# A change to a kernel

A Trainium2 kernel in raw Bass. Each change is traced through the code before it is run; then its result is given, and at the end why.

## The inputs

From the reference program:

~~~python
kernel_name = 'mk_gnn_ffn_d2_gnn_r16_0528b3'
~~~

The reference program's inputs, by name, type and shape:

~~~text
x: float32 [3125, 256]
src: int32 [50000]
dst: int32 [50000]
edge_type_16: int32 [50000]
edge_weight1: float32 [50000, 1]
L0_gnn_weight: float32 [16, 256, 256]
L0_ffn_gate_w: float32 [256, 16]
L0_ffn_gate_b: float32 [16]
L0_ffn_w1: float32 [16, 256, 512]
L0_ffn_w2: float32 [16, 256, 512]
L0_ffn_w3: float32 [16, 512, 256]
L1_gnn_W1: float32 [256, 256]
L1_gnn_a_src1: float32 [8, 32]
L1_gnn_a_dst1: float32 [8, 32]
L1_gnn_b1: float32 [256]
L1_gnn_W2: float32 [256, 256]
L1_gnn_a_src2: float32 [8, 32]
L1_gnn_a_dst2: float32 [8, 32]
L1_gnn_b2: float32 [256]
L1_ffn_sW1: float32 [256, 256]
L1_ffn_sb1: float32 [256]
L1_ffn_sW2: float32 [256, 128]
L1_ffn_sb2: float32 [128]
L1_ffn_sW3: float32 [128, 256]
L1_ffn_sb3: float32 [256]
L1_ffn_eW1: float32 [4, 256, 128]
L1_ffn_eb1: float32 [4, 128]
L1_ffn_eW2: float32 [4, 128, 64]
L1_ffn_eb2: float32 [4, 64]
L1_ffn_eW3: float32 [4, 64, 256]
L1_ffn_eb3: float32 [4, 256]
L1_ffn_gW: float32 [256, 4]
L1_ffn_gb: float32 [4]
~~~

## The kernel

This version passes the check below. Parts that the changes do not touch are left out, as marked.

~~~python
from contextlib import ExitStack
import concourse.bass as bass
from concourse import mybir
F32 = mybir.dt.float32
BF16 = mybir.dt.bfloat16
I32 = mybir.dt.int32
U32 = mybir.dt.uint32
ALU = mybir.AluOpType
ACT = mybir.ActivationFunctionType
AX = mybir.AxisListType.X
P = 128
N = 3125
NT = 25
NP = NT * P
E = 50000
EW = 2 * P
ET = 196
S = 224
NS = NT + 1
D = 256
R = 16
BIG = 1.0e30
CH = 8
CC = 2 * CH
NG4 = 4
NCH = S // CH
HW = 33
MSG = 8 * HW
ROW = MSG + 8
HID = 512
MT = (2 * NP + R * (P - 1)) // P
class Engine:
    def __init__(self, sem):
        self.sem = sem
        self.n = 0
        self.ops = []
    def put(self, fn, *args, after=(), sig=True, late=False, **kw):
        if sig:
            self.n += 1
        self.ops.append((fn, args, kw, tuple(after), (self.sem, 1) if sig else None, late))
        return (self.sem, self.n)
    def dma(self, fn, stream, *args, after=(), **kw):
        stream.n += 16
        self.ops.append((fn, args, kw, tuple(after), (stream.sem, 16), False))
        return (stream.sem, stream.n)
    def last(self):
        return (self.sem, self.n)
    def play(self, eng):
        seen = {}
        for fn, args, kw, after, inc, late in self.ops:
# ... lines 51 to 65 left out
    def __init__(self, sem):
        self.sem = sem
        self.n = 0
    def done(self):
        return (self.sem, self.n)
def build(nc, a, out):
    with ExitStack() as ctx:
        def sb(name, shape, dt=F32):
            return ctx.enter_context(nc.sbuf_tensor(name, shape, dt))
        def stream(name):
            return Stream(ctx.enter_context(nc.semaphore(name)))
        PE, DVE, AC, PL, SP = (Engine(ctx.enter_context(nc.semaphore("s_" + n)))
                               for n in ("pe", "dve", "act", "pool", "sp"))
        vec, act, ten, pool, sync = nc.vector, nc.scalar, nc.tensor, nc.gpsimd, nc.sync
        PS = ctx.enter_context(nc.psum_tensor("banks", [P, 8, 512], F32))
        B = [PS[:, i, :] for i in range(8)]
        XG = nc.dram_tensor("xg", [MT * P, D], F32, kind="Internal").ap()
        YG = nc.dram_tensor("yg", [MT * P, D], F32, kind="Internal").ap()
        TR = nc.dram_tensor("tr", [NP * R, D], F32, kind="Internal").ap()
        HT = [nc.dram_tensor(f"ht{i}", [NP, ROW], F32, kind="Internal").ap() for i in range(2)]
        SE = {k: nc.dram_tensor("se_" + k, [ET, EW], F32 if k == "nrm" else I32, kind="Internal").ap()
              for k in ("src", "dst", "rel", "nrm")}
        RD = nc.dram_tensor("rd", [S, EW], F32, kind="Internal").ap()
        DLD = nc.dram_tensor("dld", [S, EW], BF16, kind="Internal").ap()
        X = sb("X", [P, NS, D])
        XT = sb("XT", [P, 2, NP])
        ident = sb("ident", [P, P])
        iorow = sb("iorow", [P, P])
        iocol = sb("iocol", [P, 1])
        iorowb = sb("iorowb", [P, P], BF16)
        dlTb = sb("dlTb", [P, 512], BF16)
        epsc = sb("epsc", [P, 1])
        ioi = sb("ioi", [P, P], I32)
        idx1T = sb("idx1T", [P, 512], I32)
        srcT = sb("srcT", [P, 512], I32)
        nrmT = sb("nrmT", [P, 512])
        dlT = sb("dlT", [P, 512])
        laT = sb("laT", [P, 512])
# ... lines 104 to 107 left out
        xn = sb("xn", [P, 4, D])
        ARENA = 34050
        arena = sb("arena", [P, ARENA])
        top = [0]
        def take(n, shape=None, dt=F32):
            v = arena[:, top[0]:top[0] + n]
            top[0] += n
            assert top[0] <= ARENA, top[0]
            return v if dt == F32 else v.bitcast(dt)
# ... lines 117 to 119 left out
        def everyone():
            return [q.last() for q in (PE, DVE, AC, PL, SP)]
# ... lines 122 to 128 left out
        c4 = PL.put(pool.iota, ioi[:, 0:4], [[P, 4]], base=0, channel_multiplier=1, after=[k2])
        DVE.put(vec.tensor_copy, iorowb[:, :], iorow[:, :], after=[k1])
        k3 = DVE.put(vec.memset, epsc[:, :], 1e-5)
        xz = DVE.put(vec.memset, X[:, NT - 1:NS, :], 0.0)
        const = [c1, k1, k2, k3]
        x_main = SP.dma(sync.dma_start, s_x, X[:, 0:NT - 1, :],
                        a["x"][0:(NT - 1) * P, :].rearrange("(t p) d -> p t d", p=P))
        x_tail = SP.dma(sync.dma_start, s_x2, X[0:N - (NT - 1) * P, NT - 1, :], a["x"][(NT - 1) * P:N, :], after=[xz])
        free = [None] * 8
        def fr(b):
            return [free[b]] if free[b] else []
        def transpose_into_xt(i, src, ready, reuse):
            b = 6 + i % 2
            PE.put(ten.transpose, B[b][:, 0:P], src[:, 0:P], ident[:, :], after=[ready] + fr(b) + const, sig=False)
            t = PE.put(ten.transpose, B[b][:, P:2 * P], src[:, P:2 * P], ident[:, :])
            free[b] = AC.put(act.copy, XT[:, :, i * P:(i + 1) * P], B[b][:, 0:2 * P].rearrange("p (k c) -> p k c", k=2),
                             after=[t] + reuse)
            return t, free[b]
        xn_free = [None] * 4
        def layernorm(after, keep=None):
            reuse = [PE.last()]
            ag = None
            bs = [None] * 4
            for i in range(NT):
                st = DVE.put(vec.bn_stats, bns[:, i % 4, :], X[:, i, :], after=after + [t for t in [bs[i % 4]] if t])
                ag = bs[i % 4] = DVE.put(vec.bn_aggr, mv[:, i, :], bns[:, i % 4, :], after=[st])
            sq = AC.put(act.activation, rstd[:, :], mv[:, :, 1], ACT.Sqrt, bias=epsc[:, 0:1], after=[ag] + const)
            rc = DVE.put(vec.reciprocal, rstd[:, :], rstd[:, :], after=[sq])
            done = None
            for i in range(NT):
                w = [t for t in [xn_free[i % 4]] if t and keep is None]
                dst = xn[:, i % 4, :] if keep is None else keep[:, i, :]
                n = DVE.put(vec.tensor_scalar, dst, X[:, i, :], mv[:, i, 0:1], rstd[:, i:i + 1],
                            ALU.subtract, ALU.mult, after=[rc] + w)
                tp, done = transpose_into_xt(i, dst, n, reuse)
                if keep is None:
                    xn_free[i % 4] = tp
            return done
# ... lines 167 to 194 left out
        rest = E - full
# ... lines 196 to 270 left out
        q1 = DVE.put(vec.scalar_tensor_tensor, i1, rows["src"], float(R), rows["rel"], ALU.mult, ALU.add, after=[got])
        q2 = DVE.put(vec.tensor_copy, sf, rows["src"])
        for g in range(2):
            q3 = DVE.put(vec.tensor_scalar, dl[:, g, :], rows["dst"][:, g, :], d128[:, g:g + 1], None, ALU.subtract,
                         after=[d_ok])
# ... lines 276 to 281 left out
        tab = {}
        for n, (src, dst, ok) in enumerate(tabs):
            b = 2 + n % 4
            for g in range(4):
                mm = PE.put(ten.transpose, B[b][:, g * P:(g + 1) * P], src[:, g // 2, g % 2 * P:(g % 2 + 1) * P], ident[:, :],
                            after=[ok] + fr(b) + const)
            tab[n] = free[b] = DVE.put(vec.tensor_copy, dst[:, :].rearrange("p (g s a) -> p g a s", g=2, a=2),
                                       B[b].rearrange("p (g a s) -> p g a s", g=2, a=2), after=[mm])
        tab[5] = DVE.put(vec.tensor_copy, dlTb[:, :], dlT[:, :], after=[tab[3]])
        s_dl = stream("d_dl")
        for src, dst, ok in ((rr, RD, q6), (dlb, DLD, q4)):
            SP.dma(sync.dma_start, s_dl, dst[0:P, :], src[:, 0, :], after=[ok])
            SP.dma(sync.dma_start, s_dl, dst[P:S, :], src[0:S - P, 1, :])
        steps_ok = s_dl.done()
        def reg_bank(eng, name):
            return [[eng.alloc_register(f"{name}{k}_{i}") for i in range(CH)] for k in range(2)]
        class Offsets:
            def __init__(self, queue, eng, mult, most):
                self.q, self.eng, self.mult, self.most = queue, eng, mult, most
            def load(self, s0, after=()):
                bank = regs[self.q, self.mult == 8][(s0 // CH) % 2]
                self.q.put(self.eng.load, bank, doff[self.mult][0:1, s0:s0 + CH], sig=False, after=after)
            def at(self, s):
                r = regs[self.q, self.mult == 8][(s // CH) % 2][s % CH]
                return self.eng.snap(r, min_val=0, max_val=self.most)
        regs = {(DVE, False): reg_bank(vec, "rv"), (DVE, True): reg_bank(vec, "rm"), (PE, False): reg_bank(ten, "rp")}
        NG = 6
        Gr = take(NG * 2 * D).rearrange("p (n a d) -> p n a d", n=NG, a=2)
        OHr = take(NG * 2 * P).rearrange("p (n a d) -> p n a d", n=NG, a=2)
# ... lines 311 to 316 left out
        ready = [tab[0], tab[2], tab[3]] + tr_done
        def add_x(s, bank):
            def go():
                o = xf[:, bass.ds(xo.at(s), D)]
                return vec.tensor_tensor(o, o, bank[:, 0:D], ALU.add)
            return go
        LAG = 3
        for s in range(S + LAG):
            if s < S:
                n = s % NG
                w = [mmt[n]] if mmt[n] else []
                got = []
                for h in range(2):
# ... lines 330 to 346 left out
        quiet = everyone() + [x1]
        top[0] = base0
        XN = take(NT * D).rearrange("p (t d) -> p t d", t=NT)
# ... lines 350 to 366 left out
        A_ = take(NT * R)
# ... lines 368 to 380 left out
        NW = 3
# ... lines 382 to 389 left out
        YB = [take(2 * D).rearrange("p (k d) -> p k d", k=2) for _ in range(4)]
# ... lines 391 to 404 left out
        def softmax(x, w, tmp, after):
            v = DVE.put(vec.tensor_reduce, tmp[:, :, 0], x, AX, ALU.max, after=after)
            v = DVE.put(vec.tensor_tensor, x, x, tmp[:, :, 0:1].to_broadcast([P, NT, w]), ALU.subtract, after=[v])
            v = AC.put(act.activation, x, x, ACT.Exp, after=[v])
            v = DVE.put(vec.tensor_reduce, tmp[:, :, 0], x, AX, ALU.add, after=[v])
            v = DVE.put(vec.reciprocal, tmp[:, :, 1], tmp[:, :, 0], after=[v])
            return DVE.put(vec.tensor_tensor, x, x, tmp[:, :, 1:2].to_broadcast([P, NT, w]), ALU.mult, after=[v])
        def top2(x, after):
            v = None
            for i in range(NT):
                v = DVE.put(vec.max, m8[:, i, :], x[:, i, :], after=after)
            for i in range(NT):
                v = DVE.put(vec.max_index, i8[:, i, :], m8[:, i, :], x[:, i, :], after=[v])
            return DVE.put(vec.tensor_copy, i8f, i8, after=[v])
        def spread(w, wide, dst, tmp, after):
            io = iorow[:, 0:wide].rearrange("p (o r) -> p o r", o=1).to_broadcast([P, NT, wide])
            u = []
            for j, o in enumerate((dst, tmp)):
                v = DVE.put(vec.tensor_tensor, o, io, i8f[:, :, j:j + 1].to_broadcast([P, NT, wide]), ALU.is_equal, after=after)
                u.append(DVE.put(vec.tensor_tensor, o, o, w[:, :, j:j + 1].to_broadcast([P, NT, wide]), ALU.mult, after=[v]))
            return DVE.put(vec.tensor_tensor, dst, dst, tmp, ALU.add, after=u)
# ... lines 426 to 449 left out
        v2 = DVE.put(vec.tensor_tensor, inc, inc, totT, ALU.subtract, after=[v])
# ... lines 451 to 477 left out
        def weights(j, n, dst):
            def go():
                e = sync.snap(rsp[(j // 16) % 2][j % 16], min_val=0, max_val=R - 1)
                return sync.dma_start(dst.rearrange("p (o k) h -> p o k h", o=1), wv[n][:, bass.ds(e, 1), :, :])
            return go
        w_free = [None] * NW
        g_free = [None] * NW
        ew, xg = {}, {}
        def opt(t):
            return [t] if t else []
        def load_tile(j):
            b = j % NW
            if j % 16 == 0:
                SP.put(sync.load, rsp[(j // 16) % 2], eji[0:1, j:j + 16], sig=False, after=[ej_ok])
            for n, W in enumerate((W1, W2, W3)):
                ew[j] = SP.dma(weights(j, n, W[b]), s_ew[b], after=opt(w_free[b]) + [ej_ok] + quiet)
        def load_rows(j):
            b = j % NW
            xg[j] = SP.dma(sync.dma_start, s_xg[b], XGt[b], XG[j * P:(j + 1) * P, :], after=[sc] + opt(g_free[b]))
# ... lines 497 to 502 left out
        def turn(j):
            b, c = j % NW, j % 2
            for k in range(2):
                t = PE.put(ten.transpose, B[6 + c][:, k * P:(k + 1) * P], XGt[b][:, k * P:(k + 1) * P], ident[:, :],
                           after=[xg[j]] + fr(6 + c))
            g_free[b] = t
            xt_ok[j] = free[6 + c] = AC.put(act.copy, xTt[c], B[6 + c][:, 0:2 * P].rearrange("p (k c) -> p k c", k=2),
                                            after=[t] + opt(xt_free[c]) + quiet)
            if j + NW < MT:
                load_rows(j + NW)
        def up(j):
            b, c = j % NW, j % 2
            for bank, W in ((c, W1), (2 + c, W2)):
                for h in range(4):
                    for k in range(2):
                        mm = PE.put(ten.matmul, B[bank][:, h * P:(h + 1) * P], W[b][:, k, h * P:(h + 1) * P], xTt[c][:, k, :],
                                    start=(k == 0), stop=(k == 1), after=[ew[j], xt_ok[j]] + fr(bank), sig=(h == 3 and k == 1))
                if bank == c:
                    sl = free[bank] = AC.put(act.activation, sil[c], B[bank][:, :], ACT.Silu, after=[mm] + opt(sil_free[c]) + quiet)
            xt_free[c] = mm
            hid_ok[j] = free[2 + c] = sil_free[c] = DVE.put(vec.tensor_tensor, hid[c], sil[c], B[2 + c][:, :], ALU.mult,
                                                            after=[mm, sl] + opt(hid_free[c]))
        def down(j):
            b, c = j % NW, j % 2
            for h in range(4):
                mm = PE.put(ten.matmul, B[4 + c][:, 0:D], hid[c][:, h * P:(h + 1) * P], W3[b][:, h, :],
                            start=(h == 0), stop=(h == 3), after=[hid_ok[j]] + fr(4 + c), sig=(h == 3))
            hid_free[c] = w_free[b] = mm
            y = free[4 + c] = DVE.put(vec.tensor_copy, yst[c], B[4 + c][:, 0:D], after=[mm] + opt(y_free[c]))
            y_free[c] = AC.dma(act.dma_start, s_yg[c], YG[j * P:(j + 1) * P, :], yst[c], after=[y])
            if j + NW < MT:
                load_tile(j + NW)
# ... lines 535 to 553 left out
                                     ALU.mult, ALU.add, after=[v])
        xt = layernorm([DVE.last()])
        top[0] = base0
        rep = [dlT[0:8 * CH, i * EW:(i + 1) * EW] for i in range(2)]
        AS, SC = xn[:, 0, 0:P], xn[0:8 * CH, 1, :]
        SM, EE, VV = (xn[:, 2, 0:P], xn[:, 3, 0:P], nrmT[:, 0:8 * CH])
        SM, EE, VV = (v.rearrange("p (s c) -> p s c", c=8) for v in (SM, EE, VV))
        EX = [nrmT[:, (1 + i) * P:(2 + i) * P].rearrange("p (s c) -> p s c", c=8) for i in range(2)]
        ACC = take(NS * MSG)
        acc3 = ACC.rearrange("p (n c) -> p n c", c=HW)
        wx = take(2 * 272).rearrange("p (k c) -> p k c", k=2)
        bb = take(D)
        tad = take(NS * 8)
        M = take(NS * 8)
        ln_ = take(NS * 8)
        Mo = take(8)
        lo_ = take(8)
        fc = take(8)
        ft = take(NS * 8)
        TB = take(NS * 24, dt=BF16)
        TB3 = TB.rearrange("p (n c) -> p n c", c=48)
        tmid = take(NS * 8)
        Gall = take(NG4 * CC * ROW)
        G = [Gall[:, i * CC * ROW:(i + 1) * CC * ROW].rearrange("p (s c) -> p s c", c=ROW) for i in range(NG4)]
        xtf = XT[:, :, :].rearrange("p k n -> p (k n)")
        OH = [xtf[:, i * CC * P:(i + 1) * CC * P].rearrange("p (s c) -> p s c", c=P) for i in range(2)]
        OT = [xtf[:, (4 + i) * CC * P // 2:(5 + i) * CC * P // 2].bitcast(BF16) for i in range(2)]
# ... lines 581 to 584 left out
        SB = take(CC * 13, dt=BF16).rearrange("p (s c) -> p s c", c=26)
        OHb = [take(CC * P // 2, dt=BF16).rearrange("p (s c) -> p s c", c=P) for _ in range(2)]
        vp = take(CH)
        O = Gall[:, 0:5 * D].rearrange("p (t c) -> p t c", c=D)
# ... lines 589 to 593 left out
        s_gp = stream("d_gp")
        quiet = everyone() + [xt]
        mo_ = Offsets(DVE, vec, 8, (NS - 1) * 8)
        ao_ = Offsets(DVE, vec, MSG, (NS - 1) * MSG)
        to_ = Offsets(PE, ten, 48, (NS - 1) * 48)
        def keep_m(s):
            return lambda: vec.tensor_copy(Mo, M[:, bass.ds(mo_.at(s), 8)])
        def old_m(s):
            return lambda: vec.tensor_tensor(lo_, Mo, tad[:, bass.ds(mo_.at(s), 8)], ALU.add)
        def drop_m(s):
            return lambda: vec.tensor_tensor(fc, lo_, ln_[:, bass.ds(mo_.at(s), 8)], ALU.subtract)
        def rescale(s):
            def go():
                o = ACC[:, bass.ds(ao_.at(s), MSG)].rearrange("p (h c) -> p h c", c=HW)
                return vec.tensor_tensor(o, o, fc.rearrange("p (h o) -> p h o", o=1).to_broadcast([P, 8, HW]), ALU.mult)
            return go
        def max_m(s, j):
            def go():
                o = M[:, bass.ds(mo_.at(s), 8)]
                return vec.tensor_tensor(o, o, VV[:, j, :], ALU.max)
            return go
        def add_acc(s, bank):
            def go():
                o = ACC[:, bass.ds(ao_.at(s), MSG)]
                return vec.tensor_tensor(o, o, bank[:, 0:MSG], ALU.add)
            return go
        def expand(c, j, b):
            def go():
                t = TB[:, bass.ds(to_.at(c * CH + j // 2), 48)]
                return ten.matmul(B[4 + j // 8][:, 48 * (j % 8):48 * (j % 8) + 48], OT[b][:, j * P:(j + 1) * P], t,
                                  start=True, stop=True)
            return go
        def leaky(dst, src, after):
            return DVE.put(vec.scalar_tensor_tensor, dst, src, 0.2, src, ALU.mult, ALU.max, after=after)
        def gat(layer, xt, quiet):
# ... lines 629 to 636 left out
            for k in range(2):
                for n in range(2):
                    v = DVE.put(vec.tensor_tensor, wtmp, wx[:, k, 0:D], avb[:, n, :], ALU.mult,
                                after=[p_in] + ([v] if v else quiet))
                    v = DVE.put(vec.tensor_reduce, wx[:, k, D + 8 * n:D + 8 * n + 8],
                                wtmp.rearrange("p (h c) -> p h c", h=8), AX, ALU.add, after=[v])
            wx_ok = v
            z1 = DVE.put(vec.memset, tad[:, NT * 8:NS * 8], 0.0, after=quiet)
            z2 = DVE.put(vec.memset, hst, 1.0, after=quiet)
            DVE.put(vec.memset, ACC, 0.0)
            minit = DVE.put(vec.memset, M, -BIG)
            hfree = [None] * 4
            ad_ok = None
            for i in range(NT):
                b = i % 4
# ... lines 652 to 657 left out
                cp = AC.put(act.copy, hst[:, b, MSG:ROW], B[b][:, D:D + 8])
                ad_ok = free[b] = AC.put(act.copy, tad[:, i * 8:(i + 1) * 8], B[b][:, D + 8:D + 16], after=[z1])
                hfree[b] = SP.dma(sync.dma_start, s_ht[b], HT[layer][i * P:(i + 1) * P, :], hst[:, b, :], after=[cp])
            ht_ok = [s.done() for s in s_ht]
            ad3 = tad.rearrange("p (n h) -> p n h", h=8)
            tok = {}
            def thirds(dst, c, step, src, rest, after):
                v = DVE.put(vec.tensor_copy, dst[:, :, c:c + 8], src, after=after)
                yield
                v = DVE.put(vec.tensor_tensor, rest, src, dst[:, :, c:c + 8], ALU.subtract, after=[v])
                yield
                v = DVE.put(vec.tensor_copy, dst[:, :, c + step:c + step + 8], rest, after=[v])
                yield
                v = DVE.put(vec.tensor_tensor, rest, rest, dst[:, :, c + step:c + step + 8], ALU.subtract, after=[v])
                yield
                tok["sp" if dst is TB3 else "sb"] = DVE.put(vec.tensor_copy, dst[:, :, c + 2 * step:c + 2 * step + 8], rest, after=[v])
                yield
            def split(src, c, after):
                return thirds(TB3, c, 16, src.rearrange("p (n h) -> p n h", h=8), tmid.rearrange("p (n h) -> p n h", h=8), after)
            for _ in split(tad, 0, [ad_ok]):
                pass
            sp_ad = tok["sp"]
            slots = [[None] * CC for _ in range(NG4)]
            ot_free, rep_free, oh_free = [None] * 2, [None] * 2, [None] * 2
            g_in, ot_in, rep_in, oh_ok, ob_ok, ot_ok, w_ok = {}, {}, {}, {}, {}, {}, {}
            last_max = [minit]
            last_add = [minit]
            def gathers(c):
                b = c % NG4
                for j in range(CC):
                    s = c * CC + j
                    w = opt(slots[b][j // 4 * 4 + 3]) + ht_ok + quiet
                    g_in[c] = PL.dma(pool.indirect_dma_start, s_gat[b], G[b][:, j, :], None, HT[layer],
                                     bass.IndirectOffsetOnAxis(ap=srcT[:, s:s + 1], axis=0), after=w)
            def fetch(c):
                b = c % 2
                rep_in[c] = SP.dma(sync.dma_start, s_rep[b], rep[b],
                                   RD[c * CH:(c + 1) * CH, :].rearrange("s (o c) -> s o c", o=1).to_broadcast([CH, 8, EW]),
                                   after=opt(rep_free[b]) + quiet + [steps_ok])
                ot_in[c] = SP.dma(sync.dma_start, s_ot[b], OT[b],
                                  DLD[c * CH:(c + 1) * CH, :].rearrange("s c -> (s c)").rearrange("(o n) -> o n", o=1)
                                  .to_broadcast([P, CC * P]), after=opt(ot_free[b]) + ht_ok)
            def turn_scores(c):
                cp = DVE.put(vec.tensor_copy, AS.rearrange("p (a s h) -> p s a h", a=2, h=8),
                             G[c % NG4][:, :, MSG:ROW].rearrange("p (s a) h -> p s a h", a=2), after=[g_in[c]])
                for n in range(2):
                    tok["t"] = PE.put(ten.transpose, B[7][0:8 * CH, n * P:(n + 1) * P], AS[:, n * 8 * CH:(n + 1) * 8 * CH],
                                      ident[:, :], after=[cp] + fr(7))
                yield
            def masks(c):
                b = c % 2
                for q in range(0, CC, 4):
                    ob_ok[c] = DVE.put(vec.tensor_tensor, OHb[b][:, q:q + 4, :],
                                       dlTb[:, c * CC + q:c * CC + q + 4].rearrange("p (s o) -> p s o", o=1)
                                       .to_broadcast([P, 4, P]),
                                       iorowb[:, :].rearrange("p (o c) -> p o c", o=1).to_broadcast([P, 4, P]), ALU.is_equal,
                                       after=quiet + opt(oh_ok.get(c - 2)))
                    yield
                ot_ok[c] = DVE.put(vec.tensor_scalar, OT[b], OT[b], iocol[:, 0:1], None, ALU.is_equal, after=[ot_in[c]])
                yield
            def widen(c):
                b = c % 2
                oh_ok[c] = AC.put(act.copy, OH[b], OHb[b], after=[ob_ok[c]] + opt(oh_free[b]) + ht_ok)
            def ends(c):
                b = c % 2
                sc = rep_free[b] = DVE.put(vec.tensor_tensor_scan, SC, rep[b], B[7][0:8 * CH, 0:EW], -BIG, ALU.add, ALU.max,
                                           after=[tok["t"], rep_in[c]])
                for n in range(2):
                    tb = PE.put(ten.transpose, B[7][:, EW + n * 8 * CH:EW + (n + 1) * 8 * CH], SC[:, n * P:(n + 1) * P],
                                ident[0:8 * CH, 0:8 * CH], after=[sc])
                yield
                la = laT[:, c * CC:(c + 1) * CC].rearrange("p (s o) -> p s o", o=1)
                DVE.put(vec.tensor_copy, SB[:, :, 24:25], la)
                yield
                v = free[7] = DVE.put(vec.tensor_tensor, SM.rearrange("p (s a) h -> p s a h", a=2),
                                      B[7][:, EW:EW + P].rearrange("p (a s h) -> p s a h", a=2, h=8),
                                      la.rearrange("p (s a) o -> p s a o", a=2).to_broadcast([P, CH, 2, 8]), ALU.mult, after=[tb])
                yield
                yield from thirds(SB, 0, 8, SM, SM, [v])
                v = tok["sb"]
                for j in range(CC):
                    tok["m"] = PE.put(ten.matmul, B[6][:, 25 * (j // 2):25 * (j // 2) + 25], OHb[b][:, j, :], SB[:, j, 0:25],
                                      start=(j % 2 == 0), stop=(j % 2 == 1), after=[ob_ok[c], v] + fr(6), sig=(j == CC - 1))
            def values(c):
                pm = B[6][:, 0:25 * CH].rearrange("p (s c) -> p s c", c=25)
                v = DVE.put(vec.tensor_scalar, vp, pm[:, :, 24], -1.0, BIG, ALU.add, ALU.mult, after=[tok["m"]])
                yield
                v = DVE.put(vec.tensor_tensor, VV, pm[:, :, 0:8],
                            vp.rearrange("p (s o) -> p s o", o=1).to_broadcast([P, CH, 8]), ALU.add, after=[v])
                yield
                for k in (8, 16):
                    v = DVE.put(vec.tensor_tensor, VV, VV, pm[:, :, k:k + 8], ALU.add, after=[v])
                    yield
                free[6] = v
                mo_.load(c * CH)
                last_max[0] = DVE.put(keep_m(c * CH), after=[last_max[0]], late=True)
                yield
                for j in range(CH):
                    last_max[0] = DVE.put(max_m(c * CH + j, j), after=[last_max[0], v], late=True)
                    yield
            def tables(c):
                b = c % 2
                v = DVE.put(vec.tensor_tensor, ln_, M, tad, ALU.add, after=[last_max[0], sp_ad])
                yield
                v2 = leaky(ln_, ln_, [v])
                yield
                yield from split(ln_, 8, [v2])
                sp = tok["sp"]
                to_.load(c * CH)
                for j in range(CC):
                    n = 4 + j // 8
                    tok["e"] = PE.put(expand(c, j, b), after=[sp, ot_ok[c]] + fr(n), sig=(j == CC - 1))
                ot_free[b] = tok["e"]
                if c:
                    v = DVE.put(old_m(c * CH), after=[sp], late=True)
                    yield
                    v = leaky(lo_, lo_, [v])
                    yield
                    v = DVE.put(drop_m(c * CH), after=[v], late=True)
                    tok["f"] = AC.put(act.activation, fc, fc, ACT.Exp, after=[v])
                    yield
            def weights_of(c):
                pe = PS[:, 4:6, 0:384].rearrange("p b (s c) -> p b s c", c=48)
                e4 = EE.rearrange("p (b s) c -> p b s c", b=2)
                g4 = G[c % NG4][:, :, MSG:ROW].rearrange("p (b s) c -> p b s c", b=2)
                v = DVE.put(vec.tensor_tensor, e4, pe[:, :, :, 0:8], g4, ALU.add, after=[tok["e"]])
                yield
                for k in (16, 32):
                    v = DVE.put(vec.tensor_tensor, e4, e4, pe[:, :, :, k:k + 8], ALU.add, after=[v])
                    yield
                v = leaky(EE, EE, [v])
                yield
                for k in (8, 24, 40):
                    v = DVE.put(vec.tensor_tensor, e4, e4, pe[:, :, :, k:k + 8], ALU.subtract, after=[v])
                    yield
                free[4] = free[5] = v
                v = DVE.put(vec.tensor_scalar, EE, EE, 0.0, None, ALU.min, after=[v])
                tok["x"] = AC.put(act.activation, EX[c % 2], EE, ACT.Exp, after=[v])
                yield
            def weigh(c):
                g = G[c % NG4]
                w_ok[c] = []
                for q in range(0, CC, 2):
                    gm = g[:, q:q + 2, 0:MSG].rearrange("p s (h c) -> p s h c", c=HW)
                    ex = EX[c % 2][:, q:q + 2, :].rearrange("p s (h o) -> p s h o", o=1).to_broadcast([P, 2, 8, HW])
                    w_ok[c].append(DVE.put(vec.tensor_tensor, gm, gm, ex, ALU.mult, after=[tok["x"]]))
                    yield
            def open_sums(c):
                ao_.load(c * CH)
                if c:
                    last_add[0] = DVE.put(rescale(c * CH), after=[tok["f"], last_add[0]], late=True)
            mms = {}
            def products(c, j0, j1):
                b = c % 2
                for j in range(j0, j1):
                    n = j % 4
                    for h in range(2):
                        q = 2 * j + h
                        mms[j] = PE.put(ten.matmul, B[n][:, 0:MSG], OH[b][:, q, :], G[c % NG4][:, q, 0:MSG], start=(h == 0),
                                        stop=(h == 1), after=[w_ok[c][j], oh_ok[c]] + fr(n), sig=(h == 1))
                    slots[c % NG4][2 * j + 1] = oh_free[b] = mms[j]
            def adds(c, j0, j1):
                for j in range(j0, j1):
                    n = j % 4
                    last_add[0] = free[n] = DVE.put(add_acc(c * CH + j, B[n]), after=[mms[j], last_add[0]], late=True)
                    yield
            def first_sums(c):
                yield from adds(c, 0, 4)
                products(c, 4, 8)
            def weave(*chains):
                chains = list(chains)
                while chains:
                    for g in list(chains):
                        if next(g, chains) is chains:
                            chains.remove(g)
            def none():
                return iter(())
            for c in range(NG4):
                gathers(c)
            fetch(0)
            fetch(1)
            for i in range(-2, NCH):
                c, n, q = i, i + 1, i + 2
                c_on, n_on, q_on = (0 <= k < NCH for k in (c, n, q))
                if q_on:
                    weave(turn_scores(q))
                weave(tables(n) if n_on else none(), first_sums(c) if c_on else none(), masks(q) if q_on else none())
                if n_on:
                    widen(n)
                weave(weights_of(n) if n_on else none(), ends(q) if q_on else none(), adds(c, 4, 8) if c_on else none())
                weave(weigh(n) if n_on else none(), values(q) if q_on else none())
                if n_on:
                    open_sums(n)
                    products(n, 0, 4)
# ... lines 852 to 856 left out
        def heads(t0, t1, dst, after):
            k = t1 - t0
            num = acc3[:, t0 * 8:t1 * 8, 0:32]
            v = DVE.put(vec.tensor_tensor, dst.rearrange("p t (h c) -> p (t h) c", c=32), num,
                        ft[:, t0 * 8:t1 * 8].rearrange("p (n o) -> p n o", o=1).to_broadcast([P, 8 * k, 32]), ALU.mult,
                        after=after)
            return DVE.put(vec.tensor_tensor, dst, dst, bb.rearrange("p (o c) -> p o c", o=1).to_broadcast([P, k, D]),
                           ALU.add, after=[v])
        def denominators(after):
            v = DVE.put(vec.tensor_scalar, ft, acc3[:, :, 32], 1e-16, None, ALU.add, after=after)
            return DVE.put(vec.reciprocal, ft, ft, after=[v])
        ad = gat(0, xt, quiet)
        den = denominators([ad])
        v = PE.last()
# ... lines 871 to 886 left out
        quiet = everyone() + [xt]
        top[0] = base0
        s_fw = stream("d_fw")
        def load(view, src, **kw):
            return SP.dma(sync.dma_start, s_fw, view, src, after=quiet, **kw)
        sW1 = take(2 * D).rearrange("p (k c) -> p k c", k=2)
# ... lines 893 to 956 left out
        for tc in range(7):
            n0 = tc * 512
            nn = min(512, NP - n0)
            hb = tc % 2
            def layer(dst, parts, lhs, rhs, bias, after, width=P):
                nonlocal nb
                b = nb % 4
                nb += 1
                for k in range(parts):
                    mm = PE.put(ten.matmul, B[b][0:width, 0:nn], lhs(k), rhs(k), start=(k == 0), stop=(k == parts - 1),
                                after=[w_in] + after + fr(b), sig=(k == parts - 1))
                free[b] = AC.put(act.activation, dst, B[b][0:width, 0:nn], ACT.Relu, bias=bias, after=[mm])
                return mm, free[b]
            def xr(k):
                return XT[:, k, n0:n0 + nn]
# ... lines 972 to 1008 left out
        def _(eng):
            SP.play(eng)
            eng.wait_ge(s_out.sem, s_out.n)
        @block.gpsimd
        def _(eng):
            PL.play(eng)
        @block.scalar
        def _(eng):
            AC.play(eng)
        @block.tensor
        def _(eng):
            PE.play(eng)
        @block.vector
        def _(eng):
            DVE.play(eng)
_INS = ['x', 'src', 'dst', 'edge_type_16', 'edge_weight1', 'L0_gnn_weight', 'L0_ffn_gate_w', 'L0_ffn_gate_b',
# ... lines 1025 to 1028 left out
def kernel(**inputs):
# ... lines 1030 to 1034 left out
    for name in _INS:
        v = _np.ascontiguousarray(inputs[name])
        arrays[f"in_{name}_dram"] = v
        aps[name] = nc.dram_tensor(f"in_{name}_dram", v.shape, mybir.dt.from_np(v.dtype), kind="ExternalInput").ap()
    out = nc.dram_tensor("out_0_dram", (N, D), F32, kind="ExternalOutput").ap()
# ... lines 1040 to 1043 left out
~~~

## The check

Each version is built for the chip and then run in the instruction-level simulator with its race detector on. The run must end, and the outputs must be finite and agree with the reference within bounds. A version can fail by a data race, a semaphore race, a deadlock, NaN or inf, wrong values, a read of memory that it has not written, or a refusal by the build. The simulator fills memory that was never written with NaN and refuses most reads of bytes that still belong to an earlier tile.

## Change 1, to the kernel above

~~~diff
--- before.py
+++ after.py
@@ -17,6 +17,7 @@
 ET = 196
 S = 224
 NS = NT + 1
+SU = ET + NT
 D = 256
 R = 16
 BIG = 1.0e30
@@ -93,7 +94,7 @@
         iorow = sb("iorow", [P, P])
         iocol = sb("iocol", [P, 1])
         iorowb = sb("iorowb", [P, P], BF16)
-        dlTb = sb("dlTb", [P, 512], BF16)
+        onec = sb("onec", [P, 1])
         epsc = sb("epsc", [P, 1])
         ioi = sb("ioi", [P, P], I32)
         idx1T = sb("idx1T", [P, 512], I32)
@@ -129,6 +130,7 @@
         c4 = PL.put(pool.iota, ioi[:, 0:4], [[P, 4]], base=0, channel_multiplier=1, after=[k2])
         DVE.put(vec.tensor_copy, iorowb[:, :], iorow[:, :], after=[k1])
         k3 = DVE.put(vec.memset, epsc[:, :], 1e-5)
+        DVE.put(vec.memset, onec[:, :], 1.0)
         xz = DVE.put(vec.memset, X[:, NT - 1:NS, :], 0.0)
         const = [c1, k1, k2, k3]
         x_main = SP.dma(sync.dma_start, s_x, X[:, 0:NT - 1, :],
@@ -287,7 +289,6 @@
                             after=[ok] + fr(b) + const)
             tab[n] = free[b] = DVE.put(vec.tensor_copy, dst[:, :].rearrange("p (g s a) -> p g a s", g=2, a=2),
                                        B[b].rearrange("p (g a s) -> p g a s", g=2, a=2), after=[mm])
-        tab[5] = DVE.put(vec.tensor_copy, dlTb[:, :], dlT[:, :], after=[tab[3]])
         s_dl = stream("d_dl")
         for src, dst, ok in ((rr, RD, q6), (dlb, DLD, q4)):
             SP.dma(sync.dma_start, s_dl, dst[0:P, :], src[:, 0, :], after=[ok])
@@ -299,12 +300,13 @@
             def __init__(self, queue, eng, mult, most):
                 self.q, self.eng, self.mult, self.most = queue, eng, mult, most
             def load(self, s0, after=()):
-                bank = regs[self.q, self.mult == 8][(s0 // CH) % 2]
+                bank = regs[self.q, self.mult if self.mult in (8, 48) else 0][(s0 // CH) % 2]
                 self.q.put(self.eng.load, bank, doff[self.mult][0:1, s0:s0 + CH], sig=False, after=after)
             def at(self, s):
-                r = regs[self.q, self.mult == 8][(s // CH) % 2][s % CH]
+                r = regs[self.q, self.mult if self.mult in (8, 48) else 0][(s // CH) % 2][s % CH]
                 return self.eng.snap(r, min_val=0, max_val=self.most)
-        regs = {(DVE, False): reg_bank(vec, "rv"), (DVE, True): reg_bank(vec, "rm"), (PE, False): reg_bank(ten, "rp")}
+        regs = {k: reg_bank(e, n) for k, e, n in (((DVE, 0), vec, "rv"), ((DVE, 8), vec, "rm"), ((DVE, 48), vec, "rt"),
+                                                  ((PE, 48), ten, "rp"))}
         NG = 6
         Gr = take(NG * 2 * D).rearrange("p (n a d) -> p n a d", n=NG, a=2)
         OHr = take(NG * 2 * P).rearrange("p (n a d) -> p n a d", n=NG, a=2)
@@ -321,8 +323,8 @@
                 return vec.tensor_tensor(o, o, bank[:, 0:D], ALU.add)
             return go
         LAG = 3
-        for s in range(S + LAG):
-            if s < S:
+        for s in range(SU + LAG):
+            if s < SU:
                 n = s % NG
                 w = [mmt[n]] if mmt[n] else []
                 got = []
@@ -554,7 +556,7 @@
                                      ALU.mult, ALU.add, after=[v])
         xt = layernorm([DVE.last()])
         top[0] = base0
-        rep = [dlT[0:8 * CH, i * EW:(i + 1) * EW] for i in range(2)]
+        rep = [idx1T[0:8 * CH, i * EW:(i + 1) * EW].bitcast(F32) for i in range(2)]
         AS, SC = xn[:, 0, 0:P], xn[0:8 * CH, 1, :]
         SM, EE, VV = (xn[:, 2, 0:P], xn[:, 3, 0:P], nrmT[:, 0:8 * CH])
         SM, EE, VV = (v.rearrange("p (s c) -> p s c", c=8) for v in (SM, EE, VV))
@@ -563,16 +565,17 @@
         acc3 = ACC.rearrange("p (n c) -> p n c", c=HW)
         wx = take(2 * 272).rearrange("p (k c) -> p k c", k=2)
         bb = take(D)
-        tad = take(NS * 8)
-        M = take(NS * 8)
-        ln_ = take(NS * 8)
+        NW_ = NS + CH
+        tad = take(NW_ * 8)
+        M = take(NW_ * 8)
+        ln_ = take(CH * 8)
         Mo = take(8)
         lo_ = take(8)
         fc = take(8)
-        ft = take(NS * 8)
-        TB = take(NS * 24, dt=BF16)
+        ft = take(NW_ * 8)
+        TB = take(NW_ * 24, dt=BF16)
         TB3 = TB.rearrange("p (n c) -> p n c", c=48)
-        tmid = take(NS * 8)
+        tmid = take(CH * 8)
         Gall = take(NG4 * CC * ROW)
         G = [Gall[:, i * CC * ROW:(i + 1) * CC * ROW].rearrange("p (s c) -> p s c", c=ROW) for i in range(NG4)]
         xtf = XT[:, :, :].rearrange("p k n -> p (k n)")
@@ -596,12 +599,15 @@
         mo_ = Offsets(DVE, vec, 8, (NS - 1) * 8)
         ao_ = Offsets(DVE, vec, MSG, (NS - 1) * MSG)
         to_ = Offsets(PE, ten, 48, (NS - 1) * 48)
+        tb_ = Offsets(DVE, vec, 48, (NS - 1) * 48)
         def keep_m(s):
             return lambda: vec.tensor_copy(Mo, M[:, bass.ds(mo_.at(s), 8)])
         def old_m(s):
             return lambda: vec.tensor_tensor(lo_, Mo, tad[:, bass.ds(mo_.at(s), 8)], ALU.add)
-        def drop_m(s):
-            return lambda: vec.tensor_tensor(fc, lo_, ln_[:, bass.ds(mo_.at(s), 8)], ALU.subtract)
+        def window(s):
+            return lambda: vec.tensor_tensor(ln_, M[:, bass.ds(mo_.at(s), 8 * CH)], tad[:, bass.ds(mo_.at(s), 8 * CH)], ALU.add)
+        def table(s, c):
+            return TB[:, bass.ds(tb_.at(s), 48 * CH)].rearrange("p (n c) -> p n c", c=48)[:, :, c:c + 8]
         def rescale(s):
             def go():
                 o = ACC[:, bass.ds(ao_.at(s), MSG)].rearrange("p (h c) -> p h c", c=HW)
@@ -641,7 +647,7 @@
                     v = DVE.put(vec.tensor_reduce, wx[:, k, D + 8 * n:D + 8 * n + 8],
                                 wtmp.rearrange("p (h c) -> p h c", h=8), AX, ALU.add, after=[v])
             wx_ok = v
-            z1 = DVE.put(vec.memset, tad[:, NT * 8:NS * 8], 0.0, after=quiet)
+            z1 = DVE.put(vec.memset, tad[:, NT * 8:], 0.0, after=quiet)
             z2 = DVE.put(vec.memset, hst, 1.0, after=quiet)
             DVE.put(vec.memset, ACC, 0.0)
             minit = DVE.put(vec.memset, M, -BIG)
@@ -661,30 +667,35 @@
             ht_ok = [s.done() for s in s_ht]
             ad3 = tad.rearrange("p (n h) -> p n h", h=8)
             tok = {}
-            def thirds(dst, c, step, src, rest, after):
-                v = DVE.put(vec.tensor_copy, dst[:, :, c:c + 8], src, after=after)
-                yield
-                v = DVE.put(vec.tensor_tensor, rest, src, dst[:, :, c:c + 8], ALU.subtract, after=[v])
-                yield
-                v = DVE.put(vec.tensor_copy, dst[:, :, c + step:c + step + 8], rest, after=[v])
-                yield
-                v = DVE.put(vec.tensor_tensor, rest, rest, dst[:, :, c + step:c + step + 8], ALU.subtract, after=[v])
-                yield
-                tok["sp" if dst is TB3 else "sb"] = DVE.put(vec.tensor_copy, dst[:, :, c + 2 * step:c + 2 * step + 8], rest, after=[v])
-                yield
-            def split(src, c, after):
-                return thirds(TB3, c, 16, src.rearrange("p (n h) -> p n h", h=8), tmid.rearrange("p (n h) -> p n h", h=8), after)
-            for _ in split(tad, 0, [ad_ok]):
+            def thirds(name, place, src, rest, after, width=8):
+                def put(fn, *args, after):
+                    return DVE.put(lambda: fn(*(x() if callable(x) else x for x in args)), after=after, late=True)
+                v = put(vec.tensor_copy, place(0), src, after=after)
+                yield
+                v = put(vec.tensor_tensor, rest, src, place(0), ALU.subtract, after=[v])
+                yield
+                v = put(vec.tensor_copy, place(1), rest, after=[v])
+                yield
+                v = put(vec.tensor_tensor, rest, rest, place(1), ALU.subtract, after=[v])
+                yield
+                tok[name] = put(vec.tensor_copy, place(2), rest, after=[v])
+                yield
+            def whole(k):
+                return TB3[:, :, 16 * k:16 * k + 8]
+            def heads_of(v):
+                return v.rearrange("p (n h) -> p n h", h=8)
+            for _ in thirds("sp", whole, heads_of(tad), heads_of(ft), [ad_ok]):
                 pass
             sp_ad = tok["sp"]
             slots = [[None] * CC for _ in range(NG4)]
             ot_free, rep_free, oh_free = [None] * 2, [None] * 2, [None] * 2
+            mx_ok = {}
             g_in, ot_in, rep_in, oh_ok, ob_ok, ot_ok, w_ok = {}, {}, {}, {}, {}, {}, {}
             last_max = [minit]
             last_add = [minit]
             def gathers(c):
                 b = c % NG4
-                for j in range(CC):
+                for j in range(min(CC, 2 * (SU - c * CH))):
                     s = c * CC + j
                     w = opt(slots[b][j // 4 * 4 + 3]) + ht_ok + quiet
                     g_in[c] = PL.dma(pool.indirect_dma_start, s_gat[b], G[b][:, j, :], None, HT[layer],
@@ -698,7 +709,7 @@
                                   DLD[c * CH:(c + 1) * CH, :].rearrange("s c -> (s c)").rearrange("(o n) -> o n", o=1)
                                   .to_broadcast([P, CC * P]), after=opt(ot_free[b]) + ht_ok)
             def turn_scores(c):
-                cp = DVE.put(vec.tensor_copy, AS.rearrange("p (a s h) -> p s a h", a=2, h=8),
+                cp = AC.put(act.copy, AS.rearrange("p (a s h) -> p s a h", a=2, h=8),
                              G[c % NG4][:, :, MSG:ROW].rearrange("p (s a) h -> p s a h", a=2), after=[g_in[c]])
                 for n in range(2):
                     tok["t"] = PE.put(ten.transpose, B[7][0:8 * CH, n * P:(n + 1) * P], AS[:, n * 8 * CH:(n + 1) * 8 * CH],
@@ -706,13 +717,14 @@
                 yield
             def masks(c):
                 b = c % 2
-                for q in range(0, CC, 4):
-                    ob_ok[c] = DVE.put(vec.tensor_tensor, OHb[b][:, q:q + 4, :],
-                                       dlTb[:, c * CC + q:c * CC + q + 4].rearrange("p (s o) -> p s o", o=1)
-                                       .to_broadcast([P, 4, P]),
-                                       iorowb[:, :].rearrange("p (o c) -> p o c", o=1).to_broadcast([P, 4, P]), ALU.is_equal,
-                                       after=quiet + opt(oh_ok.get(c - 2)))
-                    yield
+                v = None
+                for j in range(CC):
+                    q = c * CC + j
+                    v = AC.put(act.activation, OHb[b][:, j, :], iorow[:, :], ACT.Abs, scale=-1.0, bias=dlT[:, q:q + 1],
+                               after=quiet + opt(oh_ok.get(c - 2)) + opt(mx_ok.get(c - 2)))
+                ob_ok[c] = AC.put(act.activation, OHb[b], OHb[b], ACT.Relu, scale=-1.0, bias=onec[:, 0:1], after=[v])
+            def across(c):
+                b = c % 2
                 ot_ok[c] = DVE.put(vec.tensor_scalar, OT[b], OT[b], iocol[:, 0:1], None, ALU.is_equal, after=[ot_in[c]])
                 yield
             def widen(c):
@@ -733,11 +745,12 @@
                                       B[7][:, EW:EW + P].rearrange("p (a s h) -> p s a h", a=2, h=8),
                                       la.rearrange("p (s a) o -> p s a o", a=2).to_broadcast([P, CH, 2, 8]), ALU.mult, after=[tb])
                 yield
-                yield from thirds(SB, 0, 8, SM, SM, [v])
+                yield from thirds("sb", lambda k: SB[:, :, 8 * k:8 * k + 8], SM, SM, [v])
                 v = tok["sb"]
                 for j in range(CC):
                     tok["m"] = PE.put(ten.matmul, B[6][:, 25 * (j // 2):25 * (j // 2) + 25], OHb[b][:, j, :], SB[:, j, 0:25],
                                       start=(j % 2 == 0), stop=(j % 2 == 1), after=[ob_ok[c], v] + fr(6), sig=(j == CC - 1))
+                mx_ok[c] = tok["m"]
             def values(c):
                 pm = B[6][:, 0:25 * CH].rearrange("p (s c) -> p s c", c=25)
                 v = DVE.put(vec.tensor_scalar, vp, pm[:, :, 24], -1.0, BIG, ALU.add, ALU.mult, after=[tok["m"]])
@@ -757,25 +770,27 @@
                     yield
             def tables(c):
                 b = c % 2
-                v = DVE.put(vec.tensor_tensor, ln_, M, tad, ALU.add, after=[last_max[0], sp_ad])
-                yield
-                v2 = leaky(ln_, ln_, [v])
-                yield
-                yield from split(ln_, 8, [v2])
+                to_.load(c * CH)
+                tb_.load(c * CH)
+                v = DVE.put(window(c * CH), after=[last_max[0], sp_ad], late=True)
+                yield
+                v = leaky(ln_, ln_, [v])
+                yield
+                f = None
+                if c:
+                    f = DVE.put(old_m(c * CH), after=[sp_ad], late=True)
+                    yield
+                    f = leaky(lo_, lo_, [f])
+                    yield
+                    f = DVE.put(vec.tensor_tensor, fc, lo_, ln_[:, 0:8], ALU.subtract, after=[f, v])
+                    tok["f"] = AC.put(act.activation, fc, fc, ACT.Exp, after=[f])
+                yield from thirds("sp", lambda k: lambda: table(c * CH, 8 + 16 * k), heads_of(ln_), heads_of(tmid),
+                                  [v] + opt(ot_free[1 - b]))
                 sp = tok["sp"]
-                to_.load(c * CH)
                 for j in range(CC):
                     n = 4 + j // 8
                     tok["e"] = PE.put(expand(c, j, b), after=[sp, ot_ok[c]] + fr(n), sig=(j == CC - 1))
                 ot_free[b] = tok["e"]
-                if c:
-                    v = DVE.put(old_m(c * CH), after=[sp], late=True)
-                    yield
-                    v = leaky(lo_, lo_, [v])
-                    yield
-                    v = DVE.put(drop_m(c * CH), after=[v], late=True)
-                    tok["f"] = AC.put(act.activation, fc, fc, ACT.Exp, after=[v])
-                    yield
             def weights_of(c):
                 pe = PS[:, 4:6, 0:384].rearrange("p b (s c) -> p b s c", c=48)
                 e4 = EE.rearrange("p (b s) c -> p b s c", b=2)
@@ -809,7 +824,7 @@
             mms = {}
             def products(c, j0, j1):
                 b = c % 2
-                for j in range(j0, j1):
+                for j in range(j0, min(j1, SU - c * CH)):
                     n = j % 4
                     for h in range(2):
                         q = 2 * j + h
@@ -817,7 +832,7 @@
                                         stop=(h == 1), after=[w_ok[c][j], oh_ok[c]] + fr(n), sig=(h == 1))
                     slots[c % NG4][2 * j + 1] = oh_free[b] = mms[j]
             def adds(c, j0, j1):
-                for j in range(j0, j1):
+                for j in range(j0, min(j1, SU - c * CH)):
                     n = j % 4
                     last_add[0] = free[n] = DVE.put(add_acc(c * CH + j, B[n]), after=[mms[j], last_add[0]], late=True)
                     yield
@@ -836,15 +851,19 @@
                 gathers(c)
             fetch(0)
             fetch(1)
+            masks(0)
             for i in range(-2, NCH):
                 c, n, q = i, i + 1, i + 2
                 c_on, n_on, q_on = (0 <= k < NCH for k in (c, n, q))
                 if q_on:
                     weave(turn_scores(q))
-                weave(tables(n) if n_on else none(), first_sums(c) if c_on else none(), masks(q) if q_on else none())
+                weave(tables(n) if n_on else none(), first_sums(c) if c_on else none())
                 if n_on:
                     widen(n)
-                weave(weights_of(n) if n_on else none(), ends(q) if q_on else none(), adds(c, 4, 8) if c_on else none())
+                weave(ends(q) if q_on else none(), adds(c, 4, 8) if c_on else none(), across(q) if q_on else none(),
+                      weights_of(n) if n_on else none())
+                if q + 1 < NCH:
+                    masks(q + 1)
                 weave(weigh(n) if n_on else none(), values(q) if q_on else none())
                 if n_on:
                     open_sums(n)
@@ -863,8 +882,8 @@
             return DVE.put(vec.tensor_tensor, dst, dst, bb.rearrange("p (o c) -> p o c", o=1).to_broadcast([P, k, D]),
                            ALU.add, after=[v])
         def denominators(after):
-            v = DVE.put(vec.tensor_scalar, ft, acc3[:, :, 32], 1e-16, None, ALU.add, after=after)
-            return DVE.put(vec.reciprocal, ft, ft, after=[v])
+            v = DVE.put(vec.tensor_scalar, ft[:, 0:NS * 8], acc3[:, :, 32], 1e-16, None, ALU.add, after=after)
+            return DVE.put(vec.reciprocal, ft[:, 0:NS * 8], ft[:, 0:NS * 8], after=[v])
         ad = gat(0, xt, quiet)
         den = denominators([ad])
         v = PE.last()
~~~

### Trace

1. The diff in order.
- `SU = ET + NT` = 221.
- `dlTb` and its copy go; `onec` [P,1] comes, set by a DVE memset.
- Registers are keyed by mult 0, 8, 48; a DVE bank "rt" of 16 is added.
- The first aggregation loop runs to SU.
- `rep` moves from dlT to idx1T.
- tad, M, ft, TB widen to NW_ = 34 tiles; ln_ and tmid shrink to 8 tiles.
- `window`/`table` replace full-width ln_ and the TB split; `drop_m` goes.
- `thirds` is rewritten with late operands.
- Gathers, products and adds are cut at SU.
- The AS copy in `turn_scores` moves from DVE to ACT.
- `masks` moves to ACT (Abs, Relu), with `mx_ok`; `across` holds the OT compare.
- `tables` is reordered; the main loop's weave changes and `masks` runs a chunk ahead.
- `denominators` is sliced.

2. `dlTb` removal: its printed reader was the old `masks`. The new one reads `dlT[:, q:q + 1]` as bias. dlT must therefore survive, and `rep` no longer overwrites it. idx1T takes the `rep` bytes, 64 partitions by 512 words. The `fetch` DMA waits on `quiet`, which holds `q.last()` for every engine. Closed by `after=opt(rep_free[b]) + quiet + [steps_ok]`.

3. Mask arithmetic: Abs(dl − column), then Relu(1 − that). Equal integers give 0, then 1; other integers give at least 1, then 0. Rounding to bf16 keeps 0 exact and never brings 1 or more below 1. `onec` is written on DVE before `everyone()` is formed, and the first Abs waits on `quiet`. The Relu waits on the last Abs, `after=[v]`. Values are right.

4. Window bounds. For mult 8 the largest start is 25·8 = 200, and 200 + 64 = 264 ≤ 272. For TB, 25·48 + 384 = 1584 ≤ 34·48 = 1632. tad beyond tile 25 is set by `memset, tad[:, NT * 8:]`, and M by its full memset. TB's 0, 16 and 32 columns are written for all 34 tiles by `whole`; the others come from each chunk's window. Do all eight steps of a chunk lie in tiles first..first+7? That needs steps to advance by at most one tile; the lines building the steps are left out. SU = ET + NT fits that packing, so no fault is shown.

5. TB reuse: chunk c's `thirds` overwrites a window that `expand(c-1)` may read. With b = c % 2, `opt(ot_free[1 - b])` is the last expand of c−1. Closed.

6. `old_m` waits only on sp_ad, yet reads Mo, written by `keep_m`. The window op ahead of it on DVE waited on `last_max[0]`, which is later than keep_m. ln_[:, 0:8] is the tile of step c·CH, the same entry `drop_m` took. Closed.

7. Registers: `mo_` bank c%2 is loaded in `values(c)` and used in `tables(c)` one trip later, before `values(c+2)` reloads it. `tb_` is loaded at the start of `tables(c)`. DVE now allocates 48 names; the Trainium skill does not say what the limit is.

8. OHb: `masks(q+1)` rewrites the buffer of q−1. Its readers are widen(q−1), named by `oh_ok.get(c - 2)`, and the max matmuls of q−1, named by `mx_ok.get(c - 2)`. For q+1 = 2 in trip i = −1, widen(0) ran in that trip and mx_ok[0] was set in trip −2. Both exist. Closed.

9. AS copy. AS is one buffer, `xn[:, 0, 0:P]`. Its writer is now `AC.put(act.copy, AS..., after=[g_in[c]])`; its readers are the two PE transposes, `after=[cp] + fr(7)`. What keeps the copy for chunk c+1 behind the transposes of chunk c? On DVE, the scan in `ends(c)` waited on `tok["t"]` and stood earlier in the same queue. ACT has no such wait of its own, so its queue needs walking.

10. ACT queue, first trips:
- before the loop, masks(0): 16 Abs and a Relu, waiting on quiet;
- trip i = −2 (n = −1, q = 0): copy of AS for chunk 0, waiting on g_in[0]; no widen, weights_of or tables, since n is off; ends(0), across(0) and values(0) put nothing on ACT; then masks(1), whose `oh_ok.get(-1)` and `mx_ok.get(-1)` are None, leaving quiet;
- trip i = −1 (q = 1): copy of AS for chunk 1, waiting on g_in[1].
So nothing on ACT between the two copies waits for PE or for any DVE op after the chunk 0 transposes.

11. Could g_in[1] carry the order? `gathers(1)` was issued before the loop with `opt(slots[b][...])` empty, `ht_ok` and `quiet`. All of these precede the chunk 0 transposes. Nor does the reverse path help: the transposes wait on the ACT copy, not the copy on them. The Trainium skill describes the engines as separate instruction streams synchronized only by semaphores, so PE's reads of AS for chunk 0 and ACT's write for chunk 1 have no order. The 17 mask activations between them give time, not an order.

12. Middle trip, for instance i = 5, q = 7. In trip 4, ACT ran the EX activation of weights_of(5), which waits on a DVE op. The weave lists `ends(q)` first, so the scan of ends(6), waiting on `tok["t"]` of chunk 6, is ahead of it on DVE. ACT thus learns of the transposes indirectly. Trip 0 is the same through weights_of(0) of trip −1. The last q = 27 is covered too. Only the chunk 0 to chunk 1 step lacks a chain, and it occurs in every gat call.

13. Tail: chunk 27 starts at step 216, so 5 steps remain and 10 slots are gathered. Slots 10 to 15 of G[3] hold chunk 23's finite data, and products and adds stop at 5. First bank group: `first_sums(27)` does adds 0..3, then products of step 4 only; adds(4,8) takes only step 4. `w_ok[c][j]` still has eight entries. No fault.

14. Arena growth: +64 +64 −144 +64 +192 −144 = +96 words; the remaining takes are partly left out, so no total can be formed.

15. Weighing: the arithmetic, windows and TB reuse hold. The AS overwrite at chunk 1 is unordered against the PE transposes of chunk 0, on every build of this program. Even if the timing leaves the values right, a race detector should see a write and a read of the same SBUF bytes with no path between them. The unknown register limit and arena total are weaker risks. The forecast is a data race on AS.

Verdict before the run: it fails with a data race (chance of passing: 9 in 100).

### Result

The version failed with a data race.

~~~text
RaceCondition: Single-core race (core 0)
WRITE(xn) without proper synchronization with prior op READ(xn) which is PE instruction #2549, but this WRITE is only synchronized with PE instructions through #2548.
Prior Instruction I-13488 :  PE Matmult wait:S[s_act]>=502 out=[dt.float32@banks_set+3584:[[4096, 64], [1, 128]]] in=[dt.float32@ident_set:[[128, 128], [1, 128]], dt.float32@xn_set:[[1024, 128], [1, 64]]] start_tensor_calc=True stop_tensor_calc=True is_transpose=True tile_size=(128, 64) tile_position=(0, 0)  update:S[s_pe]++1
Current Instruction I-7984 : ACT TensorCopy wait:S[d_gat1]>=256 out=[dt.float32@xn_set:[[1024, 128], [8, 8], [64, 2], [1, 8]]] in=[dt.float32@arena_set+14064:[[34050, 128], [272, 16], [1, 8]]]  update:S[s_act]++1
~~~

## Trying a fix

Step 11 found it: the current instruction, ACT's copy waiting `S[d_gat1]>=256`, is chunk 1's write of AS in `xn`. The prior read, PE #2549, is chunk 0's first AS transpose; the write is ordered only through PE #2548. A wait on `tok["t"]` is missing.

~~~diff
--- before.py
+++ after.py
@@ -711,5 +711,6 @@
             def turn_scores(c):
                 cp = AC.put(act.copy, AS.rearrange("p (a s h) -> p s a h", a=2, h=8),
-                             G[c % NG4][:, :, MSG:ROW].rearrange("p (s a) h -> p s a h", a=2), after=[g_in[c]])
+                             G[c % NG4][:, :, MSG:ROW].rearrange("p (s a) h -> p s a h", a=2),
+                             after=[g_in[c]] + opt(tok.get("t")))
                 for n in range(2):
                     tok["t"] = PE.put(ten.transpose, B[7][0:8 * CH, n * P:(n + 1) * P], AS[:, n * 8 * CH:(n + 1) * 8 * CH],
~~~

When the copy is queued, `tok["t"]` still names the previous chunk's second transpose, so both PE reads precede the overwrite; for chunk 0 it is empty. The wait names work queued earlier, so it adds no cycle, and it takes no space. The copy stays on ACT. What remains is a second race or wrong values from the reordered masks and windows, some of which rest on left-out lines; a pass is likely. Chance of passing: 81 in 100.

The patched version passed the check.

The run confirms that the wait on `tok["t"]` orders the AS overwrite behind both reads of the previous chunk, and that no further fault showed in the simulator; the patched version was not run on a chip. It cures the fault. The only order it adds is that of chunk 1's copy behind chunk 0's transposes, which the single AS buffer needs; later copies were already ordered indirectly. Putting the copy back on DVE would mend it too, but undo that move.

## Why change 1 failed

Engines are ordered only by semaphores; the Trainium skill's architecture overview states it. In the passing kernel the AS copy sat on DVE, behind the scan of `ends(0)`, which waits on `tok["t"]`. A wait on the second transpose also covers the first, since matmuls complete in program order. A chip has the same missing order, so PE could read chunk 1's scores in place of chunk 0's; the failing version was not run on one.

The trace in hindsight. The forecast was right. Steps 9 to 11 decided it, and they hold. Step 12's chain for later chunks holds too: in the weave, `ends(q)` puts its scan ahead of the DVE op that the EX activation waits on. Steps 4, 7 and 14 left open the step packing, the register limit and the arena total; the patched version, which alters only the copy's waits, settles these for the build and this check.

To carry over. When an operation moves to another engine, it loses the order that its old queue gave it. List the accesses to the same bytes that must come before or after it, here the reads of the previous contents, and find the wait, direct or through a chain, that orders each. Walk the first trips too, where a later indirect chain may not yet exist.
